# A change to a kernel

A Trainium2 kernel in raw Bass. Each change is traced through the code before it is run; then its result is given, and at the end why.

## The kernel

This version passes the check below. Parts that the changes do not touch are left out, as marked.

~~~python
from contextlib import ExitStack
import concourse.bass as bass
from concourse import mybir
P = 128
F32 = mybir.dt.float32
BF16 = mybir.dt.bfloat16
F16 = mybir.dt.float16
I32 = mybir.dt.int32
ALU = mybir.AluOpType
ACT = mybir.ActivationFunctionType
X = mybir.AxisListType.X
BIG = 1.0e30
# ... lines 13 to 16 left out
def graph_layers(nc, x, xT, src, dst, etype, w0, w1, W, WT, attn_src, attn_dst, out):
    N, D = x.shape
    E = src.shape[0]
# ... lines 20 to 30 left out
    BLK = -(-STEPS // P)
# ... lines 32 to 39 left out
    BK = NT // 2
    SPAN = 2 * P
    KR = BLK * P
    FULLR = E // KR
    PP = 4
    TB = PP * BLK
    NBT = -(-(-(-E // KR)) // PP)
    HC = P // 2
    WW = (TB * P + BK * (2 * HC - 2)) // HC
# ... lines 49 to 53 left out
    MASKED = 18
    EARLY = BK - MASKED
    WIDE_AT, WAB_AT = 20, 28
    assert WW <= P and COLS <= KR and OH <= 512 and E <= P * KR and NP_ * 512 < 2 ** 24
# ... lines 58 to 70 left out
    with ExitStack() as ctx:
# ... lines 72 to 77 left out
        region = sb("region", [P, RW], F32)
# ... lines 79 to 92 left out
        bucket_row = sb("bucket_row", [1, KR], I32)
        wab = sb("wab", [P, DC, 2 * RH], F32)
        job_row = sb("job_row", [1, 32], I32)
        ps = ctx.enter_context(nc.psum_tensor("ps", [P, 8, 512], F32))
        def view(base, at, *shape):
            n = 1
            for s in shape:
                n *= s
            v = base[:, at:at + n]
            names = "abcd"[:len(shape)]
            if len(shape) > 1:
                v = v.rearrange(f"p ({' '.join(names)}) -> p {' '.join(names)}",
                                **{k: s for k, s in zip(names, shape)})
            return v
        GA = 13312
        src_i = view(region, 0, KR).bitcast(I32)
        dst_i = view(region, KR, KR).bitcast(I32)
        loc_i = view(region, 2 * KR, KR).bitcast(I32)
        bt = view(region, 3 * KR, KR)
        v_row = view(region, 4 * KR, KR)
        q_row = view(region, 5 * KR, KR)
        inside = view(region, 6 * KR, KR)
        far = [view(region, (9 + n) * KR, KR) for n in range(2)]
        o = 11 * KR
        earlier, batch_first, batch_past = [view(region, o + P * n, P) for n in range(3)]; o += 3 * P
        wide = view(region, o, 8 * PP, 2 * BK); o += 16 * PP * BK
        jumps = view(region, o, 8 * PP, BK)
        before = view(region, o, BK, BK)
        col_upto = view(region, o + BK * BK, BLK, BK); o += 8 * PP * BK
        assert BK * BK + BLK * BK <= 8 * PP * BK
        cnt, cols_f, key, col_at, col_128, new_f, wins_to, base, start, rank, col_end = \
            [view(region, o + BK * n, BK) for n in range(11)]; o += 11 * BK
        cols_i = view(region, o, BK).bitcast(I32); o += BK
        ends_i = view(region, o, 2, BK).bitcast(I32); o += 2 * BK
        ends_f = view(region, o, 2, BK); o += 2 * BK
        wd = view(region, o, 2, BK); o += 2 * BK
        col_of = view(region, o, BLK, BK); o += BLK * BK
        assert o <= GA and P // PP == 8 * PP
        it_i = view(region, 8 * KR, KR).bitcast(I32)
        def view16(base, at, *shape):
            n = 1
            for d in shape:
                n *= d
            assert n % 2 == 0
            flat = base[:, at:at + n // 2].bitcast(F16)
            names = "abcd"[:len(shape)]
            return flat.rearrange(f"p ({' '.join(names)}) -> p {' '.join(names)}", **{k: d for k, d in zip(names, shape)})
        S_c = [view16(region, COLS // 2 * n, COLS) for n in range(2)]
        halves = [view16(region, 2 * KR + 2 * HC * n, 2, 2, HC) for n in range(2)]
        part_i = view(region, 2 * KR, KR).bitcast(I32)
        v_high, v_low = [view16(region, KR + KR // 2 * n, KR) for n in range(2)]
        same = [view16(region, 3 * KR + HC * TB // 2 * n, TB // 2, HC, 2) for n in range(2)]
        w_h, p_h = [view16(region, 5 * KR + KR // 2 * n, KR) for n in range(2)]
        grid_p = view16(region, 6 * KR, HC, 2)
        grid_w = view16(region, 7 * KR, WW, 2)
        assert HC * TB <= 2 * KR and TB % 2 == 0 and HC <= KR and WW <= KR and COLS <= KR and 4 * HC <= KR
        q_i = view(region, 9 * KR, KR).bitcast(I32)
        w_f = view(region, 10 * KR, KR)
        masks = [view(region, GA + KR // 2 * t, KR // 2).bitcast(BF16) for t in range(BK)]
# ... lines 152 to 158 stand in the diff
        y_idx = view(edge_z, o, COLS).bitcast(I32); o += COLS
        y_local = view(edge_z, o, COLS); o += COLS
        w01 = view(edge_z, o, DC, 2 * D); o += 2 * DC * D
        x_t = [view(edge_z, o + 2 * DC * P * n, DC, 2 * P) for n in range(2)]; o += 4 * DC * P
        y_two = [view(edge_z, o + 2 * D * n, 2, D) for n in range(2)]; o += 4 * D
        misc = view(nodes, NT * D, NT * H)
        w_i = view(edge_z, o, KR).bitcast(I32); o += KR
        p_i = view(edge_z, o, KR).bitcast(I32); o += KR
        v_col = view(edge_z, o, KR).bitcast(I32); o += KR
        assert o <= ZW
        w_nat = view(nodes, NT * D - R * DC * D, R, DC, D)
        sums0 = view(nodes, 0, NT * D)
        o = 0
        step_f = view(region, o, BLK, 4 * P)
        rows_i = view(region, o, 3, BLK, P).bitcast(I32); o += 3 * BLK * P
        firsts = view(region, o, KP); o += KP
        at_f = o
        rows_f = view(region, o, BLK, 4 * P); o += BLK * 4 * P
        cmp = view(region, o, KP); o += KP
        o = at_f
        dm = view(region, o, BLK, P + 1); o += BLK * (P + 1)
        valid = view(region, o, BLK, P); o += BLK * P
        kl_rows = view(region, o, BLK, KW); o += BLK * KW
        near_bf = view(region, o, BLK * P // 2).bitcast(BF16).rearrange("p (b e) -> p b e", b=BLK); o += BLK * P // 2
        near = view(region, o, BLK, P); o += BLK * P
        step_local = view(region, o, BLK, P); o += BLK * P
        square = view(region, o, 2).bitcast(I32); o += 2
        links_c = view(region, 0, 2, B)
        links_x = view(region, 2 * B, 2, H, SLOTS)
        prep_end = o
        assert at_f + BLK * 5 * P <= prep_end - BLK * P
        kf = misc[:, 16:24]
        jfi = misc[:, 32:40].bitcast(I32)
        cf = misc[:, 40:48]
        i_f = misc[:, 48:56]
        j_f = misc[:, 56:64]
        j128 = misc[:, 64:72]
        i_i = misc[:, 72:80].bitcast(I32)
        j_i = misc[:, 80:88].bitcast(I32)
        b_f = misc[:, 88:96]
        acol = misc[:, 96:96 + 2 * DC].rearrange("p (a c) -> p a c", a=2)
        hsel = misc[:, 104:108]
        tmp4 = misc[:, 112:116]
        four_i = misc[:, 128:256].bitcast(I32)
        pt_i = misc[:, 256:257].bitcast(I32)
        blk = misc[:, 264:264 + DC * 2 * H].rearrange("p (c n) -> p c n", c=DC)
        goes_f = misc[:, 192:192 + 8 * PP]
        goes_i = misc[:, 224:224 + 8 * PP].bitcast(I32)
        col_i = misc[:, 296:296 + 8 * PP].bitcast(I32)
        odd_i = misc[:, 328:328 + 8 * PP].bitcast(I32)
        goes_col = misc[:, 360:360 + 8 * PP]
        sides = misc[:, 128:128 + 16 * PP].rearrange("p (s k) -> p s k", s=2)
        o = prep_end
        wT_sb = view(region, o, DC, R * D); o += DC * R * D
        x_two = [view(region, o + 2 * D * h, 2, D) for h in range(2)]; o += 4 * D
        h_out = view(region, o, R, AW); o += R * AW
        h_rows = [h_out] + [view(region, o + R * AW * n, R, AW) for n in range(2)]
        assert 2 * R * AW <= 4 * D * RING
# ... lines 217 to 261 left out
                  [view(edge_z, 4864 + 2 * D * h, 2, D) for h in range(6)]; o += 4 * D
        assert 12 * D <= NT * RH
        assert o <= 4864
        o = 0
        den = view(region, o, NT, H); o += NT * H
        rden = view(region, o, NT, H); o += NT * H
        res = [view(region, o + 2 * D * h, 2, D) for h in range(8)]; o += 16 * D
        fin = [view(region, o + D * h, D) for h in range(8)]; o += 8 * D
        minus_mean = [view(region, o + 2 * h, 2) for h in range(4)]; o += 8
        shift = [view(region, o + 2 * h, 2) for h in range(4)]; o += 8
        moments_at = [view(region, o + 4 * h, 2, 2) for h in range(4)]; o += 16
        veps_at = [view(region, o + 2 * h, 2) for h in range(4)]; o += 8
        rstd_at = [view(region, o + 2 * h, 2) for h in range(4)]; o += 8
        names = """pads_set edges_in acol_in w_in iotas setup sort_ps sort_in y_ps y_done y_kept bt_made masked counted v_made
            wd_made cells_made scans summed wp_made split_made grids_made at_made at_filled win_v win_a moved halves_made s_near s_made
            o_ps y_ready segs0 sel0_near sel0_made added0 pool_turns rows_stored firsts_made step_rows steps_stored
            tables_ps tables_out local_out lasts_io near_kept firsts_io kl_kept links_io links_made wT_in relu_made
            stats_made stats_seen aggr_made veps_made rstd_made xn_made xt_ps xts_made unit_made unit_copied h_stored jobs_made
            begun mask_made st_near st_made b_made prod_made bsel_made z_made zl_made turned sloped run_made
            hm_made lev_ps lev_in swept picked_made fore_made drop_made carry_kept peaked shifted factors fm_made fm_ps
            scaled exps w_turned w_ready aparts sel_made acc_zero msgs segs added den_made rden_made res_made sum_made
            x2_ps fin_made""".split()
        (pads_set, edges_in, acol_in, w_in, iotas, setup, sort_ps, sort_in, y_ps, y_done, y_kept, bt_made, masked,
         counted, v_made, wd_made, cells_made, scans, summed, wp_made, split_made, grids_made, at_made, at_filled, win_v, win_a, moved,
         halves_made, s_near, s_made, o_ps, y_ready, segs0, sel0_near, sel0_made, added0, pool_turns, rows_stored,
         firsts_made, step_rows, steps_stored, tables_ps, tables_out, local_out, lasts_io, near_kept, firsts_io,
         kl_kept, links_io, links_made, wT_in, relu_made, stats_made, stats_seen, aggr_made, veps_made, rstd_made,
         xn_made, xt_ps, xts_made, unit_made, unit_copied, h_stored, jobs_made, begun, mask_made, st_near, st_made,
         b_made, prod_made, bsel_made, z_made, zl_made, turned, sloped, run_made, hm_made, lev_ps, lev_in, swept,
         picked_made, fore_made, drop_made, carry_kept, peaked, shifted, factors, fm_made, fm_ps, scaled, exps,
         w_turned, w_ready, aparts, sel_made, acc_zero, msgs, segs, added, den_made, rden_made, res_made, sum_made,
         x2_ps, fin_made) = [sem(n) for n in names]
        xt_in = [sem(f"xt_in{h}") for h in range(2)]
        y_stored = [sem(f"y_stored{h}") for h in range(2)]
        x1_kept = [sem(f"x1_kept{h}") for h in range(2)]
        near_in = [sem(f"near_in{h}") for h in range(2)]
        kl_in = [sem(f"kl_in{h}") for h in range(2)]
        links_in = [sem(f"links_in{h}") for h in range(2)]
        x1_in = [sem(f"x1_in{h}") for h in range(8)]
        stored = [sem(f"stored{h}") for h in range(4)]
        gath0 = [sem(f"gath_first{s}") for s in range(RING)]
        gath = [[sem(f"gath{s}{q}") for q in range(4)] for s in range(4)]
        block = ctx.enter_context(nc.Block())
        ds = bass.ds
        ITN = NT // 2
        assert NT % 2 == 0
        SU = {}
        PS = {"counts": 1, "v": 2, "wide": 2, "wab": 7, "q": 8, "bucket": 9}
        IN = {"v": 2, "wide": 6, "wab": 7, "q": 9, "w_f": 10, "bucket": 12, "cells": 12}
        def in_pairs(eng, first, end, body):
            with eng.Fori(0, (end - first) // 2) as i:
                for n in range(first, first + 2):
                    body(2 * i + n, n % 2, i + n // 2)
            if (end - first) % 2:
                body(end - 1, (end - 1) % 2, (end - 1) // 2)
        def is_batch(b):
            return not isinstance(b, int) or 0 <= b < NB
        def in_batches(body):
# ... lines 320 to 331 stand in the diff
        NU = 10 * (BK - 1) + 6
        def done_at(t):
            return -(-(min(t + 1, BK - 1) * USED // (BK - 1)) // 4) - 1
        def turn_at(t):
            return done_at(t) + (9 if t < BK - 1 else 13)
        LATE = 25
        assert all(done_at(t) < NG for t in range(BK)) and done_at(BK - 2) == NG - 1
        def unit_at(t, k):
            return done_at(t) + (10 if t < BK - 1 else 19) + 9 * k // 10
        def units_of(t):
            return [(h, q) for h in range(2) for q in range(5) if t < BK - 1 or h == 0 or q == 4]
        @block.vector
        def _(v):
            n = [0]
            def do(ins):
                n[0] += 1
                ins.then_inc(setup, 1)
                v.wait_ge(setup, n[0])
            v.memset(src_i, NT * P).then_inc(pads_set, 1)
            v.memset(dst_i, 0).then_inc(pads_set, 1)
            v.memset(minus_half[:, :], -0.5).then_inc(pads_set, 1)
            v.wait_ge(iotas, 2)
            do(v.tensor_copy(iota_c, it_i[:, 0:COLS]))
            do(v.tensor_copy(iota_row[:, :], it_i[:, 0:P]))
            do(v.tensor_copy(iota_n[:, :], it_i[:, 0:SPAN]))
            do(v.tensor_copy(part[:, :], pt_i))
            do(v.tensor_copy(iota8[:, :], it_i[:, 0:R]))
            do(v.tensor_scalar(four_i, it_i[:, 0:P], PP // 2, PP // 2, ALU.logical_shift_right, ALU.logical_shift_left))
            SU["iotas"] = n[0]
            do(v.tensor_scalar(ident[:, :], iota_row[:, :], part[:, 0:1], None, ALU.is_equal))
            do(v.memset(ones[:, :], 1.0))
            do(v.tensor_scalar(earlier, iota_row[:, :], part[:, 0:1], None, ALU.is_gt))
            do(v.tensor_copy(batch_first, four_i))
            do(v.tensor_scalar(batch_past, batch_first, float(PP), part[:, 0:1], ALU.add, ALU.is_gt))
            do(v.tensor_scalar(batch_first, batch_first, part[:, 0:1], None, ALU.is_gt))
            for b in range(BLK):
                last = v.tensor_scalar(kf[:, b:b + 1], part[:, 0:1], float(P * b), None, ALU.add)
            do(last)
            v.wait_ge(edges_in, 16 * 6)
            do(v.tensor_scalar(loc_i, src_i, 8, None, ALU.logical_shift_right))
            v.tensor_copy(bt, loc_i).then_inc(bt_made, 1)
            v.wait_ge(bt_made, 1)
            for t in range(MASKED):
                v.tensor_scalar(masks[t], bt, float(t), 0.0, ALU.is_equal, ALU.add,
                                accum_out=cnt[:, t:t + 1]).then_inc(masked, 1)
            do(v.tensor_scalar(loc_i, src_i, SPAN - 1, None, ALU.bitwise_and))
            do(v.scalar_tensor_tensor(out=v_row, in0=dst_i, scalar=512.0, in1=loc_i, op0=ALU.mult, op1=ALU.add))
            do(v.tensor_scalar(inside, bt, float(BK), None, ALU.is_lt))
            v.scalar_tensor_tensor(out=v_row, in0=v_row, scalar=1.0, in1=inside, op0=ALU.add,
                                   op1=ALU.mult).then_inc(v_made, 1)
            v.wait_ge(v_made, 1)
            v.wait_ge(acol_in, 32)
            do(v.memset(blk, 0.0))
            for h in range(H // DC):
                do(v.tensor_scalar(hsel[:, h:h + 1], part[:, 0:1], float(HD * h), None, ALU.is_ge))
                do(v.tensor_scalar(tmp4[:, h:h + 1], part[:, 0:1], float(HD * (h + 1)), None, ALU.is_lt))
            do(v.tensor_tensor(hsel[:, 0:4], hsel[:, 0:4], tmp4[:, 0:4], ALU.mult))
            for c in range(DC):
# ... lines 390 to 423 left out
            v.wait_ge(masked, MASKED)
            v.wait_ge(counted, BK - MASKED)
# ... lines 426 to 431 left out
            for t in range(BK):
                if t == 1:
                    v.wait_ge(sort_in, IN["v"])
                if t >= 2:
                    v.wait_ge(summed, t)
                v.tensor_tensor_scan(ranks[t % 2], ones[:, 0:1].to_broadcast([P, KR]), masks[t], start[:, t:t + 1],
                                     ALU.mult, ALU.add).then_inc(scans, 1)
                if t >= 1:
                    put(t - 1)
            put(BK - 1)
            v.wait_ge(sort_in, IN["wide"])
            do(v.scalar_tensor_tensor(out=jumps, in0=wide[:, :, 0:BK], scalar=part[:, 0:1], in1=wide[:, :, BK:2 * BK],
                                      op0=ALU.is_le, op1=ALU.mult))
            do(v.tensor_reduce(goes_f, jumps, X, ALU.add))
            do(v.tensor_scalar(goes_i, goes_f, part[:, 0:1], None, ALU.add))
            do(v.tensor_scalar(col_i, goes_i, 1, None, ALU.logical_shift_right))
            do(v.tensor_scalar(odd_i, goes_i, 1, None, ALU.bitwise_and))
            do(v.tensor_copy(goes_col, col_i))
            SU["goes"] = n[0]
            do(v.tensor_copy(sides[:, 1, :], odd_i))
            do(v.tensor_scalar(sides[:, 0, :], sides[:, 1, :], -1.0, 1.0, ALU.mult, ALU.add))
            v.tensor_scalar(part_i, v_col, 11, 4, ALU.logical_shift_right, ALU.logical_shift_left).then_inc(split_made, 1)
            v.tensor_scalar(v_col, v_col, 2047, None, ALU.bitwise_and).then_inc(split_made, 1)
            v.wait_ge(split_made, 2)
            v.tensor_copy(v_high, part_i).then_inc(split_made, 1)
            v.tensor_scalar(v_low, v_col, 2.0 ** -7, None, ALU.mult).then_inc(split_made, 1)
            v.wait_ge(sort_in, IN["q"])
            v.tensor_scalar(w_i, q_i, 6, None, ALU.logical_shift_right).then_inc(wp_made, 1)
            v.tensor_scalar(p_i, q_i, HC - 1, None, ALU.bitwise_and).then_inc(wp_made, 1)
            v.wait_ge(wp_made, 2)
            v.tensor_copy(p_h, p_i).then_inc(wp_made, 1)
            v.tensor_copy(w_h, w_i).then_inc(wp_made, 1)
            v.wait_ge(grids_made, 2)
            v.wait_ge(split_made, 4)
            v.wait_ge(wp_made, 4)
            def rows_of(row, k, n):
                return row[:, TB * k:TB * k + TB].rearrange("p (t b) -> p t b", b=2).unsqueeze(2).to_broadcast([P, TB // 2, n, 2])
            def grid(row, n):
                return row.unsqueeze(1).to_broadcast([P, TB // 2, n, 2])
            def places_of(k):
                v.tensor_tensor(same[k % 2], grid(grid_p, HC), rows_of(p_h, k, HC), ALU.is_equal).then_inc(at_made, 1)
            def values_of(k):
                v.wait_ge(at_made, k + 1)
                if k >= 3:
                    v.wait_ge(moved, k - 2)
                v.tensor_tensor(at[k % 3][:, 0, :, :, :], same[k % 2], rows_of(v_high, k, HC), ALU.mult).then_inc(at_filled, 1)
                v.tensor_tensor(at[k % 3][:, 1, :, :, :], same[k % 2], rows_of(v_low, k, HC), ALU.mult).then_inc(at_filled, 1)
            def windows_of(k):
                if k >= 4:
                    v.wait_ge(moved, k - 3)
                v.tensor_tensor(win[k % 4], grid(grid_w, WW), rows_of(w_h, k, WW), ALU.is_equal).then_inc(win_v, 1)
            def halves_of(k):
                v.wait_ge(moved, k + 1)
                if k >= 2:
                    v.wait_ge(o_ps, k - 1)
                v.tensor_tensor(halves[k % 2][0:WW, :, :, :],
                                ps[0:WW, 2 + k % 2, 0:2 * HC].rearrange("p (v n) -> p v n", v=2).unsqueeze(2)
                                .to_broadcast([WW, 2, 2, HC]),
# ... lines 490 to 495 stand in the diff
                    places_of(k + 1)
                if k + 1 < NBT and not on_scalar(k + 1):
                    windows_of(k + 1)
                if k:
                    halves_of(k - 1)
                if k == 1:
                    do(v.tensor_tensor(col_of, col_at.unsqueeze(1).to_broadcast([P, BLK, BK]),
                                       kf[:, 0:BLK].unsqueeze(2).to_broadcast([P, BLK, BK]), ALU.is_le))
                    do(v.tensor_tensor(col_upto, col_end.unsqueeze(1).to_broadcast([P, BLK, BK]),
                                       kf[:, 0:BLK].unsqueeze(2).to_broadcast([P, BLK, BK]), ALU.is_gt))
                    do(v.tensor_tensor(col_of, col_of, col_upto, ALU.mult))
                    do(v.tensor_tensor(col_of, col_of, iota_row[:, 0:BK].unsqueeze(1).to_broadcast([P, BLK, BK]), ALU.mult))
                    do(v.tensor_reduce(b_f[:, 0:BLK], col_of, X, ALU.add))
                    SU["bucket"] = n[0]
                if k == 3:
                    do(v.tensor_tensor(before[0:1, :, :], rank[0:1, :].unsqueeze(1).to_broadcast([1, BK, BK]),
                                       iota_row[0:1, 0:BK].unsqueeze(2).to_broadcast([1, BK, BK]), ALU.is_equal))
                    do(v.tensor_tensor(before[0:1, :, :], before[0:1, :, :],
                                       iota_row[0:1, 0:BK].unsqueeze(1).to_broadcast([1, BK, BK]), ALU.mult))
                    do(v.tensor_reduce(key[0:1, :], before[0:1, :, :], X, ALU.add))
                    v.tensor_copy(job_row[0:1, 0:BK], key[0:1, :]).then_inc(jobs_made, 1)
            halves_of(NBT - 1)
            for h in range(2):
                v.wait_ge(sort_in, IN["cells"] + h + 1)
                v.tensor_scalar(y_idx[:, h * OH:(h + 1) * OH], cells_i[:, h * OH:(h + 1) * OH], 9, None,
                                ALU.logical_shift_right).then_inc(y_ready, 1)
            v.wait_ge(y_ready, 2)
            do(v.tensor_scalar(cells_i, cells_i, 511, None, ALU.bitwise_and))
            v.tensor_scalar(y_local, cells_i, -1.0, None, ALU.add).then_inc(y_ready, 1)
            def pad_rows():
                for a, pad in enumerate((int(NO_NODE), 0, 0)):
                    v.memset(rows_i[:, a, FULL, :], pad).then_inc(pads_set, 1)
            def edge_rows():
                v.wait_ge(edges_in, 16 * 15)
                for a in range(3):
                    last = v.tensor_copy(rows_f[:, :, a * P:(a + 1) * P], rows_i[:, a, :, :])
                do(last)
                do(v.scalar_tensor_tensor(out=rows_f[:, :, 3 * P:4 * P], in0=rows_f[:, :, P:2 * P], scalar=float(R),
                                          in1=rows_f[:, :, 2 * P:3 * P], op0=ALU.mult, op1=ALU.add))
                SU["rows"] = n[0]
                do(v.tensor_scalar(jfi[:, 0:BLK], rows_i[:, 0, :, 0], 7, None, ALU.logical_shift_right))
                do(v.tensor_copy(cf[:, 0:BLK], jfi[:, 0:BLK]))
                for b in range(BLK):
                    last = v.tensor_scalar(cf[:, b:b + 1], cf[:, b:b + 1], part[:, 0:1], float(P * b), ALU.add, ALU.add)
                do(last)
                SU["firsts"] = n[0]
            def step_tiles():
                v.wait_ge(firsts_made, 1)
                do(v.tensor_copy(firsts, ps[:, 6:8, :].rearrange("p a n -> p (a n)")[:, 0:KP]))
            def step_tiles_of(b):
                do(v.tensor_scalar(cmp[:, 1:ET], firsts[:, 1:ET], kf[:, b:b + 1], None, ALU.is_le))
                do(v.tensor_reduce(i_f[:, b:b + 1], cmp[:, 1:ET], X, ALU.add))
                if b == BLK - 1:
                    do(v.tensor_tensor(j_f[:, 0:BLK], kf[:, 0:BLK], i_f[:, 0:BLK], ALU.subtract))
                    do(v.tensor_scalar(j128[:, 0:BLK], j_f[:, 0:BLK], float(P), None, ALU.mult))
                    do(v.tensor_copy(i_i[:, 0:BLK], i_f[:, 0:BLK]))
                    do(v.tensor_copy(j_i[:, 0:BLK], j_f[:, 0:BLK]))
                    SU["tiles"] = n[0]
# ... lines 554 to 900 left out
        def _(sp):
# ... lines 902 to 938 left out
            sp.dma_start(wT_sb, WT.rearrange("(c p) n -> p c n", p=P)).then_inc(wT_in, 16)
# ... lines 940 to 1133 left out
        def _(a):
            def by_blocks(row):
                return row.rearrange("p (t b) -> p b t", b=BLK)
            def keep_products(tile):
                par, h = tile // 2 % 2, tile % 2
                a.wait_ge(y_ps, tile + 1)
                if tile >= 4 and h == 0:
                    a.wait_ge(y_stored[par], 16 * ((tile // 2 - 2) // 2 + 1))
                a.copy(y_two[par][:, h, :], ps[:, tile % 2, 0:D]).then_inc(y_kept, 1)
                a.copy(sums0[:, tile * D:(tile + 1) * D], ps[:, tile % 2, D:2 * D]).then_inc(y_done, 1)
            keep_products(0)
            a.wait_ge(setup, SU["iotas"])
            a.wait_ge(bt_made, 1)
            for t in range(MASKED, BK):
                k = t - MASKED
                if k >= 2:
                    a.wait_ge(counted, k - 1)
                a.activation(far[k % 2], bt, ACT.Abs, bias=iota_row[:, t:t + 1], scale=-1.0).then_inc(s_near, 1)
                a.wait_ge(s_near, k + 1)
                a.activation(masks[t], far[k % 2], ACT.Relu, bias=ones[:, 0:1], scale=-1.0,
                             accum_out=cnt[:, t:t + 1]).then_inc(counted, 1)
                if k + 1 < EARLY:
                    keep_products(k + 1)
            a.wait_ge(sort_ps, PS["v"])
            for n, blocks in enumerate((slice(0, 4), slice(4, BLK))):
                a.copy(by_blocks(v_col)[:, blocks, :],
                       ps[:, 4 + n, 0:(blocks.stop - blocks.start) * P].rearrange("p (b t) -> p b t", t=P)).then_inc(sort_in, 1)
            for tile in range(EARLY, NT):
                keep_products(tile)
                if tile == WIDE_AT:
                    for n in range(4):
                        a.wait_ge(sort_ps, PS["wide"] + n + 1)
                        a.copy(wide[:, 8 * n:8 * n + 8, :],
                               ps[:, 6 + n % 2, 0:16 * BK].rearrange("p (k n) -> p k n", k=8)).then_inc(sort_in, 1)
                if tile == WAB_AT:
                    a.wait_ge(sort_ps, PS["wab"])
                    wps = ps[:, 6, 0:DC * 2 * RH].rearrange("p (c r a h) -> p c r a h", c=DC, r=R, a=2)
                    for c in range(DC):
                        a.copy(wab[:, c, 0:RH].rearrange("p (r h) -> p r h", r=R), wps[:, c, :, 0, :])
                        last = a.copy(wab[:, c, RH:2 * RH].rearrange("p (h r) -> p r h", r=R), wps[:, c, :, 1, :])
                    last.then_inc(sort_in, 1)
            a.copy(grid_p, iota_row[:, 0:HC].unsqueeze(2).to_broadcast([P, HC, 2])).then_inc(grids_made, 1)
            a.copy(grid_w, iota_row[:, 0:WW].unsqueeze(2).to_broadcast([P, WW, 2])).then_inc(grids_made, 1)
            a.wait_ge(sort_ps, PS["q"])
            for n, blocks in enumerate((slice(0, 4), slice(4, BLK))):
                a.copy(by_blocks(q_i)[:, blocks, :],
                       ps[:, 6 + n, 0:(blocks.stop - blocks.start) * P].rearrange("p (b t) -> p b t", t=P)).then_inc(sort_in, 1)
            a.wait_ge(wp_made, 2)
            a.copy(w_f, w_i).then_inc(sort_in, 1)
            a.wait_ge(sort_in, IN["w_f"])
            def windows_of(k):
                if k >= 4:
                    a.wait_ge(moved, k - 3)
                to = win[k % 4]
                for j in range(TB):
                    last = a.activation(to[:, j, :], iota_row[:, 0:WW], ACT.Abs, bias=w_f[:, TB * k + j:TB * k + j + 1],
                                        scale=-1.0)
                last.then_inc(s_near, 1)
                a.wait_ge(s_near, BK - MASKED + k // 4 + 1 + max(k - 2, 0))
                a.activation(to, to, ACT.Relu, bias=ones[:, 0:1], scale=-1.0).then_inc(win_a, 1)
            def columns_of(k):
# ... lines 1195 to 1207 stand in the diff
                    a.copy(bucket_row[0:1, 0:512], ps[0:1, 0, :]).then_inc(sort_in, 1)
                    a.copy(bucket_row[0:1, 512:KR], ps[0:1, 1, 0:KR - 512]).then_inc(sort_in, 1)
            a.wait_ge(o_ps, NBT)
            for h in range(2):
                a.activation(cells_i[:, h * OH:(h + 1) * OH], ps[:, 4 + h, 0:OH], ACT.Copy, scale=128.0).then_inc(sort_in, 1)
            a.wait_ge(y_ready, 3)
            def column_one_hots(c):
                if c >= SEL:
                    a.wait_ge(segs0, 4 * (c - SEL) + 4)
                for u in range(4):
                    last = a.activation(sel0[c % SEL][:, u, :], iota_n[:, :], ACT.Abs,
                                        bias=y_local[:, 4 * c + u:4 * c + u + 1], scale=-1.0)
                last.then_inc(sel0_near, 1)
                a.wait_ge(sel0_near, c + 1)
                a.activation(sel0[c % SEL].rearrange("p u n -> p (u n)"), sel0[c % SEL].rearrange("p u n -> p (u n)"), ACT.Relu,
                             bias=ones[:, 0:1], scale=-1.0).then_inc(sel0_made, 1)
            def turned_tables(b):
                a.wait_ge(tables_ps, b + 1)
                cols = slice(b * P, b * P + P)
                a.copy(type_t[:, cols], ps[:, 6, 0:P])
                a.copy(idx_t[:, cols], ps[:, 6, P:2 * P]).then_inc(tables_out, 1)
            a.wait_ge(jobs_made, 1)
            table_regs = [a.alloc_register(f"table_job{k}") for k in range(BK - 1)]
            a.load(table_regs, job_row[0:1, 0:BK - 1])
            jobs = [a.snap(r, min_val=0, max_val=BK - 2) for r in table_regs] + [BK - 1]
            LONE = 2 * min(t for t in range(BK) if unit_at(t, 0) >= NG) - 1
            def copy_nodes(t):
                a.wait_ge(xt_ps, t + 1)
                a.copy(xts[t % 2], ps[:, 7, :].rearrange("p (h c n) -> p h c n", h=2, c=DC)).then_inc(xts_made, 1)
            def copy_unit(t, n, h, q):
                bank = 4 + n % 2
                tile = 2 * t + h
                own = h_rows[max(tile - LONE, 0) % 3]
                a.wait_ge(unit_made, n + 1)
                if q < 4:
                    if q == 0 and tile <= LONE:
                        a.wait_ge(h_stored, 16 * tile)
                    elif q == 0:
                        a.wait_ge(segs0, COLS)
                    a.copy(own[:, 2 * q:2 * q + 2, 0:D],
                           ps[:, bank, :].rearrange("p (r n) -> p r n", r=2)).then_inc(unit_copied, 1)
                elif 2 * t + h < NT - 1:
                    a.copy(b_sb[:, ds(jobs[t] * (2 * RH) + h * RH, RH)], ps[:, bank, RH:2 * RH])
                    a.copy(own[:, :, D:AW],
                           ps[:, bank, 0:RH].rearrange("p (r n) -> p r n", r=R)).then_inc(unit_copied, 1)
                    a.wait_ge(unit_copied, n + 1)
                    if tile > LONE:
                        a.wait_ge(h_stored, 16 * tile)
                    a.dma_start(ha_d[ds(jobs[t] * (2 * P) + h * P, P), :],
                                own.rearrange("p r w -> p (r w)")).then_inc(h_stored, 16)
                else:
                    a.copy(b_sb[:, ds(jobs[t] * (2 * RH) + h * RH, RH)], ps[:, bank, RH:2 * RH]).then_inc(unit_copied, 1)
            unit = 0
            for c in range(NG + LATE + 1):
                if c < NG:
                    column_one_hots(c)
                if AT["turn"] < c <= AT["turn"] + 2 * BLK and (c - AT["turn"]) % 2 == 0:
                    turned_tables((c - AT["turn"]) // 2 - 1)
# ... lines 1266 to 1334 left out
        def _(t):
# ... lines 1336 to 1352 left out
            t.wait_ge(masked, MASKED)
            t.wait_ge(counted, BK - MASKED)
# ... lines 1355 to 1386 left out
            def move(k):
# ... lines 1388 to 1393 left out
                for j in range(TB):
                    mm = t.matmul(ps[0:WW, 2 + k % 2, 0:2 * HC], lhsT=win[k % 4][:, j, :] if on_scalar(k) else win[k % 4][:, j // 2, :, j % 2],
                                  rhs=at[k % 3][:, :, j // 2, :, j % 2],
                                  start=(j == 0), stop=(j == TB - 1))
                mm.then_inc(moved, 1)
            def settle(k):
                t.wait_ge(halves_made, k + 1)
                t.wait_ge(s_made, k + 1)
                for n in range(2):
                    for h in range(2):
                        mm = t.matmul(ps[:, 4 + h, 0:OH], lhsT=halves[k % 2][0:WW, n, :, :].rearrange("p s n -> p (s n)"),
                                      rhs=S_c[k % 2][0:WW, h * OH:(h + 1) * OH], start=(k == 0 and n == 0),
                                      stop=(k == NBT - 1 and n == 1))
                mm.then_inc(o_ps, 1)
            for k in range(NBT):
                move(k)
                if k == 1:
                    t.wait_ge(setup, SU["bucket"])
                    t.wait_ge(y_done, NT)
                    for b in range(BLK):
                        mm = t.matmul(ps[0:1, b // 4, (b % 4) * P:(b % 4) * P + P], lhsT=b_f[:, b:b + 1], rhs=ident[:, :],
                                      start=True, stop=True)
                    mm.then_inc(sort_ps, 1)
                if k:
                    settle(k - 1)
            settle(NBT - 1)
            t.wait_ge(sort_in, IN["bucket"])
            def sum_columns(c):
                t.wait_ge(gath0[c % RING], 64 * (c // RING + 1))
                t.wait_ge(sel0_made, c + 1)
                for u in range(4):
                    if c:
                        t.wait_ge(added0, 4 * (c - 1) + u + 1)
                    for h in range(2):
                        mm = t.matmul(ps[:, u, h * D:(h + 1) * D], lhsT=sel0[c % SEL][:, u, h * P:(h + 1) * P],
                                      rhs=rows0[c % RING][:, u, :], start=True, stop=True)
                    mm.then_inc(segs0, 1)
            def first_edges():
                t.wait_ge(setup, SU["firsts"])
                for b in range(BLK):
                    mm = t.matmul(ps[:, 6 + b // 4, (b % 4) * P:(b % 4) * P + P], lhsT=cf[:, b:b + 1].to_broadcast([P, P]),
                                  rhs=ident[:, :], start=True, stop=True)
                mm.then_inc(firsts_made, 1)
            def turn_tables(b):
                t.wait_ge(setup, SU["local"])
                if b >= 1:
                    t.wait_ge(tables_out, b)
                    t.wait_ge(local_out, b)
                for n in range(2):
                    t.transpose(ps[:, 6, n * P:n * P + P], step_f[:, b, (n + 2) * P:(n + 3) * P], ident[:, :])
                t.transpose(ps[:, 6, 2 * P:3 * P], step_local[:, b, :], ident[:, :]).then_inc(tables_ps, 1)
            def turn_nodes(job):
                par = job % 2
                t.wait_ge(xn_made, 2 * job + 2)
                if job:
                    t.wait_ge(xts_made, job)
                for h in range(2):
                    for c in range(DC):
                        mm = t.transpose(ps[:, 7, (h * DC + c) * P:(h * DC + c + 1) * P],
                                         xn[par][:, h, c * P:(c + 1) * P], ident[:, :])
                mm.then_inc(xt_ps, 1)
# ... lines 1455 to 1460 stand in the diff
                    if q < 4:
                        mm = t.matmul(ps[:, 4 + n % 2, :], lhsT=xts[par][:, h, c, :],
                                      rhs=wT_sb[:, c, 512 * q:512 * q + 512], start=(c == 0), stop=(c == DC - 1))
                    else:
# ... lines 1465 to 1471 stand in the diff
                    sum_columns(c)
                if c == AT["firsts"]:
                    first_edges()
                if AT["turn"] < c <= AT["turn"] + 2 * BLK and (c - AT["turn"]) % 2 == 1:
                    turn_tables((c - AT["turn"]) // 2)
                for job in range(BK):
                    if c == turn_at(job):
                        turn_nodes(job)
                    for k, (h, q) in enumerate(units_of(job)):
                        if c == unit_at(job, k):
                            table_unit(job, unit, h, q)
                            unit += 1
            assert unit == NU
            t.wait_ge(tables_out, BLK)
            t.wait_ge(local_out, BLK)
            t.wait_ge(steps_stored, 32)
            t.wait_ge(added0, COLS)
            t.wait_ge(unit_copied, NU)
            t.wait_ge(begun, 1)
            t.sem_inc(segs, 64)
            tile_regs = [t.alloc_register(f"score_tile{k}") for k in range(B)]
            def tiles_of(b, half):
                regs = tile_regs[8 * half:8 * half + 8]
                t.load(regs, tile_row[0:1, ds(B * b + 8 * half, 8)])
                return [t.snap(r, min_val=0, max_val=NT - 1) for r in regs]
            def destination_scores(b, q):
                t.wait_ge(st_made, 4 * b + q + 1)
                if b and q % 2 == 0:
                    t.wait_ge(prod_made, 2 * b - 1 + q // 2)
                tile = halves_at[b, q // 2][4 * (q % 2):4 * (q % 2) + 4]
                for u in range(4):
                    at_col = RH * (4 * (q % 2) + u)
                    mm = t.matmul(ps[:, 5 + q // 2, at_col:at_col + RH], lhsT=st[q][:, u, :],
                                  rhs=b_sb[:, ds(tile[u] * RH, RH)], start=True, stop=True)
                mm.then_inc(b_made, 1)
            def factor_rows(b):
                t.wait_ge(fm_made, b + 1)
                t.wait_ge(sel_made, 4 * b + 1)
                t.wait_ge(added, B * b + 1)
                t.matmul(ps[:, 0, AW:AW + H], lhsT=sel[0][:, 0, :], rhs=fm, start=True, stop=True).then_inc(fm_ps, 1)
            def sum_edges(b, q):
                if q == 0:
                    t.wait_ge(w_ready, b + 1)
                t.wait_ge(msgs, 4 * b + q + 1)
                t.wait_ge(sel_made, 4 * b + q + 1)
                for u in range(4):
                    t.wait_ge(added, B * b + 4 * q + u + 1)
                    t.matmul(ps[:, u, 0:AW], lhsT=sel[q][:, u, :], rhs=rows[b % 4][:, 4 * q + u, :],
                             start=True, stop=True).then_inc(segs, 1)
            halves_at = {}
            def batch(i):
                h = i % 2
                p, c, a, o, ahead = is_batch(i + 1), is_batch(i), is_batch(i - 1), is_batch(i - 2), is_batch(i + 2)
                if p:
                    destination_scores(i + 1, 2)
                if a:
                    t.wait_ge(exps, i)
                    if i >= 2:
# ... lines 1530 to 1593 left out
~~~

## The check

Each version is built for the chip and then run in the instruction-level simulator with its race detector on. The run must end, and the outputs must be finite and agree with the reference within bounds. A version can fail by a data race, a semaphore race, a deadlock, NaN or inf, wrong values, a read of memory that it has not written, or a refusal by the build. The simulator fills memory that was never written with NaN and refuses most reads of bytes that still belong to an earlier tile.

## Change 1, to the kernel above

~~~diff
--- before.py
+++ after.py
@@ -152,7 +152,8 @@
         iota_c = view(region, RW - COLS, COLS)
         cells_i = iota_c.bitcast(I32)
         assert BK * KR // 2 <= RW - GA - COLS and 2 * COLS <= 2 * KR
-        win = [view16(region, GA, TB, WW)] + [view16(region, GA + TB * WW // 2 * n, TB // 2, WW, 2) for n in range(1, 4)]
+        win = [view16(region, GA + TB * WW // 2 * n, TB, WW) if n == 2 else
+               view16(region, GA + TB * WW // 2 * n, TB // 2, WW, 2) for n in range(4)]
         at = [view16(region, GA + 2 * TB * WW + TB * HC * n, 2, TB // 2, HC, 2) for n in range(3)]
         assert GA + 2 * TB * WW + 3 * TB * HC <= RW - COLS
         o = 0
@@ -320,12 +321,12 @@
             for i in range(-2, NB + 2):
                 body(i)
         def on_scalar(k):
-            return k % 4 == 0
+            return k % 4 == 2
         def window_ready(eng, k):
             if on_scalar(k):
                 eng.wait_ge(win_a, k // 4 + 1)
             else:
-                eng.wait_ge(win_v, k - k // 4)
+                eng.wait_ge(win_v, k + 1 - (k + 2) // 4)
         AT = {"pads": 0, "rows": 3, "firsts": 4, "tiles": 5, "gather": 19, "local": 22, "turn": 22, "edges": 26,
               "borders": 31, "whole": 36, "links": 43}
         USED = (E + BK * (P - 1)) // P
@@ -490,6 +491,7 @@
                                 sides[0:WW, :, k].unsqueeze(1).unsqueeze(3).to_broadcast([WW, 2, 2, HC]),
                                 ALU.mult).then_inc(halves_made, 1)
             places_of(0)
+            windows_of(0)
             for k in range(NBT):
                 values_of(k)
                 if k + 1 < NBT:
@@ -1195,13 +1197,13 @@
                 if k >= 2:
                     a.wait_ge(o_ps, k - 1)
                 a.activation(S_c[k % 2], iota_c, ACT.Abs, bias=goes_col[:, k:k + 1], scale=-1.0).then_inc(s_near, 1)
-                a.wait_ge(s_near, BK - MASKED + k + 1 + (k + 6) // 4)
+                a.wait_ge(s_near, BK - MASKED + k + 2 + min(k // 4, (NBT - 3) // 4))
                 a.activation(S_c[k % 2], S_c[k % 2], ACT.Relu, bias=ones[:, 0:1], scale=-1.0).then_inc(s_made, 1)
             a.wait_ge(setup, SU["goes"])
-            windows_of(0)
+            windows_of(2)
             for k in range(NBT):
                 columns_of(k)
-                if k % 4 == 1 and k + 3 < NBT:
+                if k % 4 == 3 and k + 3 < NBT:
                     windows_of(k + 3)
                 if k == 2:
                     a.wait_ge(sort_ps, PS["bucket"])
@@ -1455,6 +1457,8 @@
             def table_unit(job, n, h, q):
                 par = job % 2
                 t.wait_ge(xts_made, job + 1)
+                if n == 0:
+                    t.wait_ge(wT_in, 16)
                 if n >= 2:
                     t.wait_ge(unit_copied, n - 1)
                 for c in range(DC):
@@ -1465,7 +1469,6 @@
                         mm = t.matmul(ps[:, 4 + n % 2, 0:2 * RH], lhsT=xts[par][:, h, c, :], rhs=wab[:, c, :],
                                       start=(c == 0), stop=(c == DC - 1))
                 mm.then_inc(unit_made, 1)
-            t.wait_ge(wT_in, 16)
             unit = 0
             for c in range(NG + LATE):
                 if c < NG:
~~~

### Trace

1. Hunks in order.
- `win`: slot 2 takes the plain layout `[TB, WW]`; slots 0, 1 and 3 take the paired layout `[TB // 2, WW, 2]`. Bytes in `region` from GA stay the same.
- `on_scalar` and `window_ready`: the residue moves from 0 to 2; the counts of `win_a` and `win_v` change.
- Vector: `windows_of(0)` is added after `places_of(0)`; it touches `win[0]`, `w_h`, `grid_w`, `win_v`.
- Scalar: a new `s_near` count in `columns_of`, first window 2 instead of 0, later windows issued at k % 4 == 3.
- Tensor: `wT_in` is waited for inside `table_unit` at n == 0, no longer before the column loop.

2. Do layout and reader agree? Slot is k % 4. The matmul reads `win[k % 4][:, j, :] if on_scalar(k) else win[k % 4][:, j // 2, :, j % 2]`. For k = 2, 6, 10 the slot is 2, plain. For k = 0, 1, 3, 4 the slot is 0, 1, 3, 0, paired. ScalarE writes `to[:, j, :]` into slot 2 only; VectorE's `grid(grid_w, WW)` comparison has shape [P, TB//2, WW, 2] and goes to slots 0, 1, 3. Each slot still holds TB*WW halves, so the size and the start of `at` are unchanged. Shapes match for every k.

3. Is every window produced exactly once? VectorE makes 0 before the loop, then k+1 when `k + 1 < NBT and not on_scalar(k + 1)`: 1, 3, 4, 5, 7, and so on. ScalarE makes 2, then k+3 at k = 3, 7, 11: 6, 10, 14. The guard `k + 3 < NBT` drops only windows that do not exist. The union is 0 to NBT-1 with no repeat, given NBT of at least 3; the `k == 3` job code needs at least 4.

4. `win_v` threshold `k + 1 - (k + 2) // 4`: k=0 gives 1, k=1 gives 2, k=3 gives 3, k=4 gives 4, k=5 gives 5, k=7 gives 6. The made order 0, 1, 3, 4, 5, 7 gives the same numbers. `win_a`: k=2 gives 1, k=6 gives 2, k=10 gives 3, each the ordinal of the ScalarE window. Each semaphore has one incrementing engine in these lines, so no other increment stands in for the wanted one.

5. `s_near` on ScalarE, above the base BK - MASKED. `windows_of(2)` increments to 1 and waits for 2//4 + 1 + max(0, 0) = 1. Columns 0, 1, 2, 3 bring 2, 3, 4, 5 and wait for k + 2 + 0 = 2, 3, 4, 5. Window 6 at k=3 brings 6 and waits for 1 + 1 + 4 = 6. Column 4 brings 7 and waits for 6 + 1 = 7. Column 7 brings 10 against 9 + 1 = 10; window 10 brings 11 against 2 + 1 + 8 = 11; column 8 brings 12 against 10 + 2 = 12.

6. The cap at the end: windows inside the loop run for k = 3, 7, ... up to NBT - 4, which is (NBT - 3) // 4 of them. For NBT = 32 that is 7 (k = 3 to 27); column 31 has 1 + 32 + 7 = 40 increments and waits for 33 + 7 = 40. For NBT = 30, k = 3 to 23 gives 6; column 28 waits for 30 + min(7, 6) = 36 and has 1 + 29 + 6 = 36. Too high a count would hang and too low would let Relu read unfinished Abs results; neither occurs.

7. Reuse of slots. VectorE window 4 into slot 0 waits `moved >= 1`, that is move(0) finished. Window 5 waits 2, window 7 waits 4. ScalarE window 6 waits `moved >= 3`, so move(2) has finished reading slot 2. Each k waits for k - 4, the previous tenant.

8. Does a first write to `win[0]` on VectorE or `win[2]` on ScalarE clobber a live mask? Both overlay `masks`. VectorE's scans read masks, and `put` ends before `sort_in >= IN["q"]`, since q is produced from the put rows; VectorE waits for that before the windows. ScalarE passes `a.wait_ge(setup, SU["goes"])`, after the scans on VectorE's queue, and has waited `sort_ps >= PS["q"]`. The body of `put` and the early matmuls are left out, but the passing code already let VectorE write slot 1 and ScalarE write slot 0, over the same family of masks, behind these same waits.

9. Are the inputs of the added `windows_of(0)` ready? It reads `w_h` and `grid_w`. Immediately before come `v.wait_ge(grids_made, 2)` and `v.wait_ge(wp_made, 4)`; wp_made counts to 4 only when both `p_h` and `w_h` are copied. ScalarE's `w_f` is covered by its wait for `IN["w_f"]`. These two close the operands.

10. Deadlock around the first trips: Tensor move(0) needs `win_v` 1 and at 0, both before any wait on Tensor. VectorE at k=1 runs halves_of(0) on moved 1, then the bucket steps. Tensor runs move(1) with window 1, made at VectorE k=0, then waits for `SU["bucket"]`, which VectorE reaches. ScalarE has window 2 ready before columns. At k=3 it waits `o_ps >= 2`, meaning settle(1), which Tensor issues after move(2). Window 6 then needs moved 3, already met. VectorE at k=3 needs moved 1 for window 4 and moved 3 for halves_of(2). Middle trip: ScalarE k=7 waits o_ps 6 (settle(5), after move(6)), window 10 needs moved 7; move(6) was window 6, made at k=3. No cycle.

11. The moved `wT_in`. Units run in order, so the first call has `unit` = 0 and n == 0; job 0, k 0 is the earliest `unit_at`. Later matmuls on `wT_sb` follow that wait on the same queue. The q == 4 units read `wab`, covered by the wait for `IN["bucket"]` = 12, past `IN["wab"]` = 7. Does anything before unit 0 need `wT_sb`? `sum_columns` reads `sel0` and `rows0`, `first_edges` reads `cf` and `ident`, `turn_nodes` reads `xn` and `ident`; none reads it.

12. Did the old wait order a PSUM bank by accident? The Trainium skill's PSUM page says two engines on one bank and quadrant collide, so each is checked. sum_columns(0) writes banks 0 to 3. Banks 0 and 1 were read by the bucket copies, waited for by `sort_in >= 12`. Banks 2 and 3 were read by VectorE's halves; settle(NBT-1) waits `halves_made >= NBT`. Banks 4 and 5 hold cells; `sel0_made >= 1` comes after ScalarE's `y_ready >= 3`, which VectorE raises only after the cells copies. Units start after that. Banks 6 and 7 in `first_edges` were last read by the q copies, with sort_in 9 below 12.

13. Could the SP queue's wT load depend on Tensor work after the old wait, or on changed totals of `win_a` or `win_v`? Lines 902 to 938 are left out, so its waits are not visible. Delaying Tensor's wait only removes an obligation, so no new cycle arises from it. Earlier sum_columns work writes only PSUM, with `gath0`, `sel0_made` and `added0` still gating it.

14. Weighing: counts, layouts, reuse waits and banks all agree. The riskiest new access is the ScalarE write of window 6 over slot 2, closed by `a.wait_ge(moved, k - 3)`; next is the early run of `sum_columns`, closed by `t.wait_ge(sort_in, IN["bucket"])` and `halves_made`. The remaining doubt is in left-out lines. The forecast is a pass.

Verdict before the run: it passes the check (chance of passing: 90 in 100).

### Result

The version passed the check.

## Why change 1 passed

A near version deadlocked:

~~~text
DeadlockException: Deadlock detected!
simulate(): machine quiescent with 22 timeline(s) still parked — deadlock:
  core 0 I-24905: parked on SemWait { wait: SyncWait { sync_type: semaphore, id: 100, ant_name: Some("pads_set"), wait_mode: sem_ge_imm, wait_value: Some(6), wait_reg: None }, receive_overhead_ns: 0 }
  core 0 I-25492: parked on SemWait { wait: SyncWait { sync_type: semaphore, id: 131, ant_name: Some("y_ready"), wait_mode: sem_ge_imm, wait_value: Some(1), wait_reg: None }, receive_overhead_ns: 8 }
[cut]
~~~

From that version to this one:

~~~diff
--- before.py
+++ after.py
@@ -1198,5 +1198,5 @@
                     a.wait_ge(o_ps, k - 1)
                 a.activation(S_c[k % 2], iota_c, ACT.Abs, bias=goes_col[:, k:k + 1], scale=-1.0).then_inc(s_near, 1)
-                a.wait_ge(s_near, BK - MASKED + k + 2 + k // 4)
+                a.wait_ge(s_near, BK - MASKED + k + 2 + min(k // 4, (NBT - 3) // 4))
                 a.activation(S_c[k % 2], S_c[k % 2], ACT.Relu, bias=ones[:, 0:1], scale=-1.0).then_inc(s_made, 1)
             a.wait_ge(setup, SU["goes"])
@@ -1458,4 +1458,6 @@
                 par = job % 2
                 t.wait_ge(xts_made, job + 1)
+                if n == 0:
+                    t.wait_ge(wT_in, 16)
                 if n >= 2:
                     t.wait_ge(unit_copied, n - 1)
@@ -1468,5 +1470,4 @@
                                       start=(c == 0), stop=(c == DC - 1))
                 mm.then_inc(unit_made, 1)
-            t.wait_ge(wT_in, 16)
             unit = 0
             for c in range(NG + LATE):
~~~

The likeliest place to break is the `s_near` count in the last columns, which `min(k // 4, (NBT - 3) // 4)` keeps exact. ScalarE makes `windows_of(k + 3)` only under `k % 4 == 3 and k + 3 < NBT`, so exactly (NBT - 3) // 4 windows follow `windows_of(2)`.

The near version waited for plain `k // 4`. When NBT % 4 is 1 or 2, that counts a window nobody makes. With NBT = 30 as an example, column 28 has 1 + 29 + 6 = 36 increments above the base, while the near line asks for 30 + 7 = 37. ScalarE then parks before its `cells_i` copies, so VectorE never gets `sort_in` past `IN["cells"]`.

The message fits: `y_ready` was awaited at 1, and its first increment stands behind that wait. `pads_set` at 6 likely needs the three memsets of `pad_rows` on top of the three at the start. The value of NBT is not printed and the excerpt is cut, so the parked column is not named. The residue follows from the printed code, though: the kernel before the change passed with an uncapped `(k + 6) // 4` under `k % 4 == 1 and k + 3 < NBT`, and that count is met in every column only when NBT % 4 is 1 or 2, which is where the near line asks for one increment too many.

The moved `wT_in` wait is not the cause: in the near version it stood after `settle(NBT - 1)`, and `cells_i` needs only that. The rule comes from the code: a wait on a semaphore that only its own engine raises may not exceed the increments issued before it.

The trace in hindsight. The forecast was right. Step 6 decided it: it counted the dropped windows, and its 40 against 40 and 36 against 36 recount correctly, as do the counts of steps 4, 5 and 7. Steps 8 and 13 rested partly on left-out lines (the body of `put`, the SP queue); step 8 also leaned on the passing kernel's slots. The pass settles those doubts for the simulated run, not for a chip.

To carry over. When a wait on a semaphore shared by two producers is recounted, recount the last trips too: a guard such as `k + 3 < NBT` stops one producer early, so the threshold needs the same cap where it would otherwise count what the guard drops.
